# A change to a kernel

A Trainium2 kernel in raw Bass. Each change is traced through the code before it is run; then its result is given, and at the end why.

## The inputs

From the reference program:

~~~python
kernel_name = 'mk_prb_d1_jaxref_r8_92d24f'
~~~

The reference program's inputs, by name, type and shape:

~~~text
L0_attn_x: float32 [2, 1024, 128]
L0_attn_in_proj_w: float32 [4, 384, 128]
L0_attn_in_proj_b: float32 [4, 384]
L0_attn_out_proj_w: float32 [4, 128, 128]
L0_attn_out_proj_b: float32 [4, 128]
L0_attn_ffn1_w: float32 [4, 512, 128]
L0_attn_ffn1_b: float32 [4, 512]
L0_attn_ffn2_w: float32 [4, 128, 512]
L0_attn_ffn2_b: float32 [4, 128]
L0_attn_ln1_w: float32 [4, 128]
L0_attn_ln1_b: float32 [4, 128]
L0_attn_ln2_w: float32 [4, 128]
L0_attn_ln2_b: float32 [4, 128]
L0_attn_final_w: float32 [128]
L0_attn_final_b: float32 [128]
L0_ffn_router_w: float32 [128, 8]
L0_ffn_router_b: float32 [8]
L0_ffn_w1: float32 [8, 128, 512]
L0_ffn_b1: float32 [8, 512]
L0_ffn_w2: float32 [8, 512, 128]
L0_ffn_b2: float32 [8, 128]
~~~

## The kernel

This version passes the check below. Parts that the changes do not touch are left out, as marked.

~~~python
from contextlib import ExitStack
import concourse.bass as bass
from concourse import mybir
# ... lines 4 to 10 stand in the diff
ds = bass.ds
B, T, D, L, H, F, E = 2, 1024, 128, 4, 16, 512, 8
P = 128
HD = D // H
NT = B * T // P
# ... lines 16 to 18 left out
FT = F // P
ROWS = 64
EPS = 1e-5
QSCALE = float(HD) ** -0.5
TILES = 40
GROUP = 4
RANKS = 2 * NT
# ... lines 26 to 46 left out
CHUNKS = (("X", 0), ("X", 1), ("E", 0), ("E", 1))
# ... lines 48 to 78 left out
END = [((), k, c) for k, c in
       [("wo", 0), ("wo", 1), ("ln2", 0), ("ln2", 1)] + [("h", (k, f)) for k in (0, 1) for f in range(FT)]
       + [("y", 0), ("y", 1)]]
END_BANK = (0, 1, 2, 3, 4, 5, 6, 7, 0, 1, 2, 3, 4, 5)
END_AFTER = (0,) * 4 + (4,) * 8 + (12, 12)
def number(contents, kind, which):
    return [e[1:] for e in contents].index((kind, which))
# ... lines 86 to 95 left out
def gelus_before(b, f):
    if f is None:
        return 0
    return 1 + 7 * f if b == 1 else 5 + 7 * f
def group_of(k, b, f):
# ... lines 101 to 107 stand in the diff
        def sem(name):
            return ctx.enter_context(nc.semaphore(name))
        def dram(name, shape, dt=F32):
            return nc.dram_tensor(name, shape, dt, kind="Internal").ap()
        PS = ctx.enter_context(nc.psum_tensor("PS", [P, 8, 512], F32))
# ... lines 113 to 117 left out
        xs = dram("xs", [TILES * P, D])
        ys = dram("ys", [TILES * P, D])
        idf = sb("idf", [P, P])
        idb = sb("idb", [P, P], BF16)
        io8 = sb("io8", [P, E])
        mk1 = sb("mk1", [P, 2, P], BF16)
# ... lines 124 to 135 stand in the diff
        wR = sb("wR", [P, 2, D])
# ... lines 137 to 144 stand in the diff
        xin = sb("xin", [P, NT, D])
        xr = sb("xr", [P, NT, D])
        both = sb("both", [P, 2, NT, D])
        xe = both[:, 1, :, :]
        xc = sb("xc", [P, NT, D])
# ... lines 150 to 154 left out
        lg = sb("lg", [P, NT, E])
        v8 = sb("v8", [P, NT, E])
        i8 = sb("i8", [P, NT, E], U32)
        i8f = sb("i8f", [P, NT, E])
        gd = sb("gd", [P, NT])
        ge = sb("ge", [P, NT])
        g1 = sb("g1", [P, NT])
        g2 = sb("g2", [P, NT])
        eq = sb("eq", [P, E, RANKS])
        cum = sb("cum", [P, E, RANKS])
        lg3 = sb("lg3", [P, E, RANKS])[:, :, :]
        turns = sb("turns", [P, TILES, E])[:, :, :]
        ne = sb("ne", [P, E])
        te = sb("te", [P, E])
        ti = sb("ti", [P, E])
        off = sb("off", [P, E])
# ... lines 171 to 177 stand in the diff
        parts = sb("parts", [P, 3, 2, T], BF16)
        vsb = sb("vsb", [P, UN, TB, G * HD])
# ... lines 180 to 186 left out
        mrow = sb("mrow", [G * 3, 2, T], BF16)
        PR = sb("PR", [P, 4, 2, 512])
# ... lines 189 to 197 stand in the diff
        S = {n: sem(n) for n in names}
        c_ldl = [sem(f"c_ldl{i}") for i in range(2)]
# ... lines 200 to 212 left out
        kcov = kcon.bitcast(BF16)
        qcov = qcon.bitcast(BF16)
# ... lines 215 to 220 left out
        MISC = PS[:, 7, :]
        TURN = MISC.bitcast(BF16)[0:3 * G, 0:512]
        x0 = both[:, 0, :, :].rearrange("p t d -> p (t d)")
        xsv = xs.rearrange("(g t p) d -> g p t d", t=GROUP, p=P)
        ysv = ys.rearrange("(g t p) d -> g p t d", t=GROUP, p=P)
        def wait_apart(eng, semaphore, value):
            eng.wait_ge(semaphore, value)
            eng.sem_inc(passed, 1)
# ... lines 229 to 231 left out
        def _(sp):
            for h in range(2):
                sp.dma_start(xin[:, TB * h:TB * h + TB, :], xv[:, TB * h:TB * h + TB, :]).then_inc(S["c_x"], 16)
# ... lines 235 to 246 stand in the diff
                sp.dma_start(wA[:, :], cA[ds(q, 1), :, :].rearrange("l p n -> (l p) n")).then_inc(S["c_wA"], 16)
                sp.dma_start(wV[:, :], rA[ds(q, 1), 0, :].to_broadcast([P, D])).then_inc(S["c_wA"], 16)
# ... lines 249 to 262 stand in the diff
            weights_A(0)
            sp.wait_ge(S["c_const"], 16 * 13)
            sp.dma_start(xs.rearrange("(t p) d -> p t d", p=P), zero[:, :].unsqueeze(1).to_broadcast([P, TILES, D]))\
                .then_inc(S["c_zero"], 16)
            for b in range(B):
                for dst, src in ((kfill, kcov), (qfill, qcov)):
                    sp.dma_start(dst[b, :, 6:8, :], src).then_inc(S["c_con"], 16)
            sp.wait_ge(S["c_con"], 64)
# ... lines 271 to 275 left out
            def staging(m, row, c, parts_of):
                cols = slice(512 * c, 512 * c + 512)
                for part in parts_of:
                    wait_apart(sp, S[("s_hi", "s_mid", "s_lo")[part]], m + 1)
                    for s, dst in ((0, qfill), (1, kfill)):
                        for blocks in (Q_PARTS, K_PARTS)[s][part]:
                            n = len(range(8)[blocks])
                            sp.dma_start(dst[row, :, blocks, cols],
                                         parts[:, part, s, cols].unsqueeze(1).to_broadcast([P, n, 512]))\
                                .then_inc(c_stg[row][c], 16)
            def minus_max(n, par, half):
                wait_apart(sp, S["s_taken"], n + 1)
# ... lines 288 to 312 left out
            def reciprocals_in(f, row):
                wait_apart(sp, c_rec[row], 16 * f + 16)
                sp.dma_start(rT[:, row, :], orec[half_heads(row), :].unsqueeze(1).to_broadcast([H, HD, T]))\
# ... lines 316 to 318 left out
            def phase(p, b, f, q, base, contents):
# ... lines 320 to 322 left out
                for j in range(PH):
                    U, u, par = PH * p + j, PH * b + j, j % 2
                    minus_max(base + number(contents, "turn%d" % j, 1), par, 1)
                    if j == 0 and f is not None:
                        reciprocals_out(p, row)
                        if b == 1:
                            wait_apart(sp, S["s_taken"], base)
# ... lines 330 to 335 stand in the diff
                    outputs(u, U, 0)
# ... lines 337 to 349 stand in the diff
                        for half in range(2):
                            wait_apart(sp, S["s_s2"], 24 * U + (8, 24)[half])
                            if j == 2:
                                wait_apart(sp, c_stg[row][half], STG * (q + 1))
# ... lines 354 to 360 stand in the diff
            for c in range(2):
                staging(c, 0, c, (0, 1, 2))
# ... lines 363 to 366 left out
            minus_max(number(START, "turn0", 0), 0, 0)
            phase(0, 0, None, 0, len(START), FIRST_PLAN)
            with sp.Fori(0, L - 1, 1) as l:
                phase(2 * l + 1, 1, l, l + 1, odd_base(l), ODD_PLAN)
                phase(2 * l + 2, 0, l, l + 1, even_base(l), EVEN_PLAN)
            phase(7, 1, L - 1, None, odd_base(L - 1), LAST_PLAN)
            sums_in(8, L - 1, 1)
            reciprocals_out(8, 1)
            reciprocals_in(L - 1, 1)
            for row in range(B):
                for c in range(2):
                    sp.wait_ge(S["s_fin"], 3 * (2 * row + c) + 3)
                    sp.dma_start(ov[:, half_tiles(row, c), :], xc[:, half_tiles(row, c), :]).then_inc(S["c_out"], 16)
            sp.wait_ge(S["c_out"], 64)
        @block.gpsimd
        def _(pool):
            pool.memset(mhalf[:, :], -0.5).then_inc(S["s_ms"], 1)
            pool.memset(vbuf[:, :, :, :, :], 1.0).then_inc(S["s_ms"], 1)
            pool.memset(mx[:, :, :, :, :], -3.0e38).then_inc(S["s_ms"], 1)
            pool.wait_ge(S["s_ms"], 3)
# ... lines 387 to 399 left out
            def add_bias(which, idx, row, c, src=xr):
                pool.wait_ge(S["s_lnxc"], idx + 1)
                tiles = xr[:, half_tiles(row, c), :]
                pool.tensor_tensor(tiles, src[:, half_tiles(row, c), :], wR[:, which:which + 1, :].to_broadcast([P, 4, D]), ALU.add)\
# ... lines 404 to 407 left out
            def max_parts(U, par, half):
                n = 2 * U + half
                tiles = slice(4 * half, 4 * half + 4)
                wait_apart(pool, S["s_negm"], n + 1)
                pool.tensor_copy(mp[:, par, tiles, :, 0], negm[:, par, tiles, :]).then_inc(S["s_mpool"], 1)
                pool.wait_ge(S["s_mpool"], 4 * n + 1)
                pool.tensor_tensor(mres[:, par, tiles, :], negm[:, par, tiles, :], mp[:, par, tiles, :, 0],
                                   ALU.subtract).then_inc(S["s_mpool"], 1)
                wait_apart(pool, S["s_mpool"], 4 * n + 2)
                pool.tensor_copy(mp[:, par, tiles, :, 1], mres[:, par, tiles, :]).then_inc(S["s_mpool"], 1)
                pool.wait_ge(S["s_mpool"], 4 * n + 3)
                pool.tensor_tensor(mp[:, par, tiles, :, 2], mres[:, par, tiles, :], mp[:, par, tiles, :, 1],
                                   ALU.subtract).then_inc(S["s_mpool"], 1)
            def scatter(first, last):
# ... lines 422 to 427 stand in the diff
                                            in_offset=bass.IndirectOffsetOnAxis(ap=slot[:, k:k + 1], axis=0))\
                        .then_inc(S["c_both"], 16)
            def combine(row, c):
                tiles = half_tiles(row, c)
                n = 4 * (2 * row + c)
                for k, g in enumerate((g1, g2)):
                    pool.tensor_tensor(both[:, k, tiles, :], both[:, k, tiles, :],
                                       g[:, tiles].unsqueeze(2).to_broadcast([P, 4, D]), ALU.mult).then_inc(S["s_both"], 1)
                for k in range(2):
                    wait_apart(pool, S["s_both"], n + 2 + k)
                    pool.tensor_tensor(xin[:, tiles, :], xin[:, tiles, :], both[:, k, tiles, :], ALU.add)\
                        .then_inc(S["s_both"], 1)
            def phase(p, b, f, q, base, contents):
                row = 1 - b
                for j in range(PH):
# ... lines 443 to 447 left out
                    if j < 3 or q is not None:
                        if j == 3:
                            wait_apart(pool, S["s_taken"], base + number(contents, "v", 1) + 1)
                        wait_apart(pool, S["s_pv"], 12 * U + CR_PV)
# ... lines 452 to 465 stand in the diff
                        gather(16 * j, 16 * j + 16)
                    if q is None and j == 2:
                        wait_apart(pool, S["c_both"], 16 * RANKS)
                        for half in range(4):
                            combine(half // 2, half % 2)
# ... lines 471 to 477 stand in the diff
                        for c in range(2):
                            rstd_of(4 * p + 6 + c, c)
                            if q is not None:
                                if c == 0:
                                    wait_apart(pool, S["c_wA"], 48 * (q + 1))
# ... lines 483 to 495 left out
            pool.wait_ge(S["s_taken"], number(START, "v", 1) + 1)
            values(0, 0)
            pool.wait_ge(S["c_wA"], 48)
# ... lines 499 to 502 left out
            with pool.Fori(0, L - 1, 1) as l:
                phase(2 * l + 1, 1, l, l + 1, odd_base(l), ODD_PLAN)
                phase(2 * l + 2, 0, l, l + 1, even_base(l), EVEN_PLAN)
            phase(7, 1, L - 1, None, odd_base(L - 1), LAST_PLAN)
# ... lines 507 to 512 left out
        @block.scalar
        def _(act):
            act.sem_inc(S["s_exp"], CR_EXP)
# ... lines 516 to 522 stand in the diff
            def x0_out(k):
                act.wait_ge(S["s_lnT"], k + 1)
                act.activation(x0[:, 512 * k:512 * k + 512], PS[:, k, :], ACT.Copy).then_inc(S["s_lnev"], 1)
            def turn_out(n, U, par, half):
                act.wait_ge(S["s_full"], n + 1)
                act.activation(mrow[:, par, 512 * half:512 * half + 512], TURN, ACT.Copy).then_inc(S["s_taken"], 1)
            def h_out(n, k, f, b):
                act.wait_ge(S["s_full"], n + 1)
                act.activation(hb[:, HBUF[k], f, :], MISC, ACT.Identity, bias=wF[:, 2 * F + f:2 * F + f + 1])\
                    .then_inc(S["s_taken"], 1)
            def xt_out(n):
                act.wait_ge(S["s_full"], n + 1)
                act.activation(xGT[:, :], MISC, ACT.Copy).then_inc(S["s_taken"], 1)
            def gelu(chunk, taken):
                act.wait_ge(S["s_taken"], taken)
                act.activation(hb[:, HBUF[chunk], :, :], hb[:, HBUF[chunk], :, :], ACT.Gelu).then_inc(S["s_gelu"], 1)
            def split_hi(m, row, c, taken):
                cols = slice(512 * c, 512 * c + 512)
                act.wait_ge(S["s_taken"], taken)
# ... lines 542 to 554 left out
            def sums_out(U, qh):
# ... lines 556 to 558 left out
                act.activation(osb[:, qh, :], PS[:, 4, :], ACT.Copy).then_inc(S["s_oev"], 1)
# ... lines 560 to 602 left out
            act.wait_ge(S["s_gd"], 1)
            act.activation(ge[:, :], gd[:, :], ACT.Exp).then_inc(S["s_ge"], 1)
# ... lines 605 to 612 left out
            for c in range(2):
                n = number(END, "ln2", c)
                norm_out(base + n, 2, L - 1, 1, c, END_BANK[n])
            for k in (0, 1):
                gelu(k, base + number(END, "h", (k, 3)) + 1)
        @block.tensor
        def _(pe):
            pe.sem_inc(S["s_pv"], CR_PV)
            def taken(n):
                if not (isinstance(n, int) and n == 0):
                    pe.wait_ge(S["s_taken"], n)
            def turn(n, U, par, half):
                pe.wait_ge(S["s_mpool"], 4 * (2 * U + half) + 4)
                taken(n)
# ... lines 627 to 630 left out
            def norm_turn(n, idx, row, c, bank=7):
                pe.wait_ge(S["s_lnxc"], idx + 1)
                taken(n)
                for t in range(4):
# ... lines 635 to 661 stand in the diff
                        last = pe.matmul(PS[:, bank, P * j:P * j + P], hb[:, HBUF[k], m, P * j:P * j + P],
# ... lines 663 to 673 stand in the diff
                    last = pe.matmul(PS[:, bank, P * t:P * t + P], OT[:, row, P * (4 * c + t):P * (4 * c + t) + P],
                                     wB[:, 0:D], start=True, stop=True)
                last.then_inc(S["s_full"], 1)
            def project(n, s, q, row, c, bank=7):
                if s == 0:
                    wait_apart(pe, S["c_wA"], 48 * (q + 1))
                taken(n)
                if s < 2:
                    last = pe.matmul(PS[:, bank, :], wA[:, D * s:D * s + D], xnT[:, row, 512 * c:512 * c + 512],
                                     start=True, stop=True)
                else:
                    for t in range(4):
                        last = pe.matmul(PS[:, bank, P * t:P * t + P], xnT[:, row, P * (4 * c + t):P * (4 * c + t) + P],
                                         wA[:, 2 * D:3 * D], start=True, stop=True)
# ... lines 688 to 724 left out
            def p2_values(U, par, t):
# ... lines 726 to 731 left out
                for h in range(G):
                    last = pe.matmul(PS[32 * h:32 * h + 32, 4, q0 - 512 * qh:512], vbuf[:, par, kt, h, :],
# ... lines 734 to 736 left out
            def phase(p, b, f, q, base, contents):
                row = 1 - b
                g0 = gelus_before(b, f)
                done = chunks_of(b, f, q)
                for j in range(PH):
                    U, par, nth = PH * p + j, j % 2, 2 * p + j // 2
                    more = j < 3 or q is not None
                    for s in range(SLOTS):
# ... lines 745 to 747 left out
                        for n, (spots, kind, which) in enumerate(contents):
                            if (j, s) in spots:
                                if kind[:4] == "turn" and which == 1:
                                    turn(base + n, U, par, 1)
                                if kind[:4] == "turn" and which == 0:
                                    turn(base + n, U + 1, 1 - par, 0)
# ... lines 754 to 760 stand in the diff
                                    norm_turn(base + n, 4 * p + 4 + which, row, which)
                                if kind == "ln1":
                                    norm_turn(base + n, 4 * p + 6 + which, row, which)
                                if kind in ("q", "k", "v"):
                                    project(base + n, "qkv".index(kind), q, row, which)
# ... lines 766 to 772 stand in the diff
                            p2_values(U - 1, 1 - par, JOBN - 1)
                        if s % 2 == 1 and s >= 3:
                            p2_values(U, par, s // 2 - 1)
            pe.wait_ge(S["c_const"], 16 * 13)
            for n, (_, kind, c) in enumerate(START):
                if kind == "ln1":
                    norm_turn(START_AFTER[n], 2 + c, 0, c, START_BANK[n])
                if kind in ("q", "k", "v"):
                    project(START_AFTER[n], "qkv".index(kind), 0, 0, c, START_BANK[n])
            for k in range(4):
                pe.wait_ge(S["s_lnxc"], (1, 2, 5, 6)[k])
                for t in range(4):
                    last = pe.transpose(PS[:, k, P * t:P * t + P], xe[:, 4 * k + t, :], idf[:, :])
                last.then_inc(S["s_lnT"], 1)
            pe.wait_ge(S["s_lnev"], 4)
            for t in range(NT):
                last = pe.matmul(PS[:, 4, E * t:E * t + E], x0[:, P * t:P * t + P], rw[:, :], start=True, stop=True)
            last.then_inc(S["s_lgp"], 1)
            pe.wait_ge(S["s_taken"], 8)
            for k in range(P1N):
                p1_step(0, 0, 0, 0, k, first=True)
                if k == 8:
                    pe.wait_ge(S["s_g"], 3)
                    pe.matmul(PS[:, 0, 0:E * RANKS], tri[:, :], eq[:, :, :].rearrange("p e k -> p (e k)"), start=True, stop=True)
                    pe.matmul(PS[:, 1, 0:E * RANKS], ones[:, 0:P], eq[:, :, :].rearrange("p e k -> p (e k)"),
                              start=True, stop=True).then_inc(S["s_rank"], 1)
                if k == 20:
                    turn(number(START, "turn0", 0), 0, 0, 0)
            pe.wait_ge(S["s_route"], 1)
            phase(0, 0, None, 0, len(START), FIRST_PLAN)
            with pe.Fori(0, L - 1, 1) as l:
                phase(2 * l + 1, 1, l, l + 1, odd_base(l), ODD_PLAN)
                phase(2 * l + 2, 0, l, l + 1, even_base(l), EVEN_PLAN)
            phase(7, 1, L - 1, None, odd_base(L - 1), LAST_PLAN)
            p2_values(L * UN - 1, 1, JOBN - 1)
            base = odd_base(L - 1) + len(LAST_PLAN)
            for n, (_, kind, which) in enumerate(END):
                after, bank = base + END_AFTER[n], END_BANK[n]
                if n == 0:
                    pe.wait_ge(S["s_oev"], 2 * L * UN + CR_OEV)
                    pe.wait_ge(S["s_p1m"], L * UN * P1N)
                if kind == "wo":
                    attention_out(after, 14 + which, L - 1, 1, which, bank)
# ... lines 816 to 825 stand in the diff
                dve.sem_inc(c_o[qh], ODMA)
                dve.sem_inc(c_od[qh], 16)
# ... lines 828 to 836 left out
            def ln_var(idx, c):
                dve.wait_ge(S["s_lnag"], idx + 1)
                dve.tensor_scalar(ve[:, c, :], mv[:, c, :, 1], EPS, None, ALU.add).then_inc(S["s_lnve"], 1)
# ... lines 840 to 843 left out
            def ln_apply(idx, row, c, src, dst, tiles=(0, 1, 2, 3)):
                if tiles[0] == 0:
                    dve.wait_ge(S["s_lnrs"], idx + 1)
                for t in tiles:
                    tile = TB * row + 4 * c + t
                    last = dve.tensor_scalar(dst[:, tile, :], src[:, tile, :], mv[:, c, t, 0:1],
                                             rstd[:, c, t:t + 1], ALU.subtract, ALU.mult)
                if tiles[-1] == 3:
                    last.then_inc(S["s_lnxc"], 1)
            def h_out(n, k, f, b, bank):
                dve.wait_ge(S["s_full"], n + 1)
                if CHUNKS[k][0] == "X":
                    dve.tensor_scalar(hb[:, HBUF[k], f, :], PS[:, bank, :], wF[:, 2 * F + f:2 * F + f + 1], None, ALU.add)\
                        .then_inc(S["s_taken"], 1)
# ... lines 858 to 871 stand in the diff
                    tiles = xr[:, half_tiles(row, c), :]
                    last = dve.tensor_tensor(tiles, PS[:, bank, :].rearrange("p (t d) -> p t d", t=4), tiles, ALU.add)
                last.then_inc(S["s_taken"], 1)
            def wo_out(n, biases, row, c, bank):
                wait_apart(dve, S["s_bias"], biases)
                dve.wait_ge(S["s_full"], n + 1)
                tiles = xr[:, half_tiles(row, c), :]
                dve.tensor_tensor(tiles, PS[:, bank, :].rearrange("p (t d) -> p t d", t=4), tiles, ALU.add)\
                    .then_inc(S["s_taken"], 1)
            def qk_out(n, s, row, c, bank):
                dve.wait_ge(S["s_full"], n + 1)
                dve.tensor_scalar(x32[:, row, s, 512 * c:512 * c + 512], PS[:, bank, :], wA[:, 3 * D + 2 + s:3 * D + 3 + s],
                                  QSCALE if s == 0 else 1.0, ALU.add, ALU.mult).then_inc(S["s_taken"], 1)
            def v_out(n, row, c, bank):
                dve.wait_ge(S["s_full"], n + 1)
                dve.tensor_tensor(vsb[:, 4 * row:4 * row + 4, 4 * c:4 * c + 4, :].rearrange("p g k e -> p k g e"),
                                  PS[:, bank, :].rearrange("p (k g e) -> p k g e", k=4, g=4),
                                  wV[:, :].rearrange("p (o g e) -> p o g e", o=1, g=4).to_broadcast([P, 4, 4, G * HD]),
                                  ALU.add).then_inc(S["s_taken"], 1)
            def out_of_bank(n, kind, which, g, biases, b, row, bank=7):
# ... lines 892 to 909 left out
            def final(row, c, idx):
                dve.wait_ge(S["s_lnxc"], idx + 1)
                o = xc[:, half_tiles(row, c), :]
                dve.wait_ge(S["s_both"], 4 * (2 * row + c) + 4)
# ... lines 914 to 918 left out
            def maximum(U, par, k):
# ... lines 920 to 924 left out
                if k == P1L - 1 or k == P1N - 1:
                    tiles = slice(0, 4) if k == P1L - 1 else slice(4, 8)
# ... lines 927 to 929 left out
            def ln_step(idx, row, c, first, now, ready, src=xr):
                (j, k), (j0, s0) = now, first
                if (j, k) == (j0, 2 * s0 + 1):
                    if ready is not None:
                        wait_apart(dve, S["s_taken"], ready)
# ... lines 935 to 970 left out
            dve.wait_ge(S["c_x"], 16 * 2)
# ... lines 972 to 984 left out
            for c in range(2):
                ln_apply(4 + c, 1, c, xin, xe)
# ... lines 987 to 993 stand in the diff
            last.then_inc(S["s_v8"], 1)
            dve.wait_ge(S["s_v8"], 1)
            dve.tensor_tensor(gd[:, :], v8[:, :, 1], v8[:, :, 0], ALU.subtract).then_inc(S["s_gd"], 1)
            for t in range(NT):
                last = dve.max_index(i8[:, t, :], v8[:, t, :], lg[:, t, :])
            last.then_inc(S["s_i8"], 1)
            dve.wait_ge(S["s_i8"], 1)
            dve.tensor_copy(i8f[:, :, :], i8[:, :, :]).then_inc(S["s_g"], 1)
            dve.wait_ge(S["s_g"], 1)
            for k in range(2):
                dve.tensor_tensor(eq[:, :, NT * k:NT * k + NT], io8[:, :].unsqueeze(2).to_broadcast([P, E, NT]),
                                  i8f[:, :, k].unsqueeze(1).to_broadcast([P, E, NT]), ALU.is_equal).then_inc(S["s_g"], 1)
            dve.wait_ge(S["s_ge"], 1)
            dve.tensor_scalar(gd[:, :], ge[:, :], 1.0, None, ALU.add).then_inc(S["s_g"], 1)
            dve.wait_ge(S["s_g"], 4)
            dve.reciprocal(g1[:, :], gd[:, :]).then_inc(S["s_g"], 1)
            dve.wait_ge(S["s_g"], 5)
            dve.tensor_tensor(g2[:, :], ge[:, :], g1[:, :], ALU.mult).then_inc(S["s_g"], 1)
            before_rank = PS[:, 0, 0:E * RANKS].rearrange("p (e k) -> p e k", e=E)
            totals = PS[:, 1, 0:E * RANKS].rearrange("p (e k) -> p e k", e=E)
            def routing(step):
                if step == 0:
                    dve.wait_ge(S["s_rank"], 1)
                    dve.tensor_tensor_scan(cum[:, :, :].rearrange("p e k -> p (e k)"), ones[:, :], PS[:, 1, 0:E * RANKS], 0.0,
                                           ALU.mult, ALU.add).then_inc(S["s_g"], 1)
                    dve.tensor_reduce(ne[:, :], totals, AXX, ALU.add).then_inc(S["s_g"], 1)
                    dve.wait_ge(S["s_g"], 8)
                    dve.tensor_tensor(lg3, ne[:, :].unsqueeze(2).to_broadcast([P, E, RANKS]),
                                      bound[:, :].unsqueeze(1).to_broadcast([P, E, RANKS]), ALU.is_gt).then_inc(S["s_g"], 1)
                    dve.wait_ge(S["s_g"], 9)
                    dve.tensor_reduce(te[:, :], lg3, AXX, ALU.add).then_inc(S["s_g"], 1)
                    dve.wait_ge(S["s_g"], 10)
                    dve.tensor_tensor_scan(ti[:, :], ones[:, 0:E], te[:, :], 0.0, ALU.mult, ALU.add).then_inc(S["s_g"], 1)
                    dve.wait_ge(S["s_g"], 11)
                    dve.tensor_tensor(te[:, :], ti[:, :], te[:, :], ALU.subtract).then_inc(S["s_g"], 1)
                    dve.wait_ge(S["s_g"], 12)
                    dve.scalar_tensor_tensor(out=off[:, :], in0=te[:, :], scalar=float(P), in1=ne[:, :],
                                             op0=ALU.mult, op1=ALU.add).then_inc(S["s_g"], 1)
                    dve.wait_ge(S["s_g"], 13)
                    dve.tensor_tensor(off[:, :], off[:, :], cum[:, :, RANKS - 1], ALU.subtract).then_inc(S["s_g"], 1)
                if step == 1:
                    dve.tensor_tensor(cum[:, :, :], cum[:, :, :], totals, ALU.subtract).then_inc(S["s_g"], 1)
                    dve.wait_ge(S["s_g"], 15)
                    dve.tensor_tensor(cum[:, :, :], cum[:, :, :], before_rank, ALU.add).then_inc(S["s_g"], 1)
                    dve.wait_ge(S["s_g"], 16)
                    dve.tensor_tensor(cum[:, :, :], cum[:, :, :], off[:, :].unsqueeze(2).to_broadcast([P, E, RANKS]),
                                      ALU.add).then_inc(S["s_g"], 1)
                if step == 2:
                    dve.wait_ge(S["s_g"], 17)
                    dve.tensor_tensor(cum[:, :, :], cum[:, :, :], eq[:, :, :], ALU.mult).then_inc(S["s_g"], 1)
                    dve.wait_ge(S["s_g"], 18)
                    dve.tensor_reduce(slotf[:, :], cum[:, :, :].rearrange("p e k -> p k e"), AXX, ALU.add).then_inc(S["s_g"], 1)
                    dve.wait_ge(S["s_g"], 19)
# ... lines 1047 to 1057 stand in the diff
                if k in (10, 16, 22, 28):
                    routing((k - 10) // 6)
            phase(0, 0, None, 0, len(START), FIRST_PLAN)
            with dve.Fori(0, L - 1, 1) as l:
                phase(2 * l + 1, 1, l, l + 1, odd_base(l), ODD_PLAN)
                phase(2 * l + 2, 0, l, l + 1, even_base(l), EVEN_PLAN)
            phase(7, 1, L - 1, None, odd_base(L - 1), LAST_PLAN)
            base = odd_base(L - 1) + len(LAST_PLAN)
            for n, (_, kind, which) in enumerate(END):
                if (kind, which) == ("wo", 0):
                    reciprocals(L - 1, 1)
                    for c in range(2):
                        normalise(L - 1, 1, c)
                out_of_bank(base + n, kind, which, 0, 4 * 7 + 2, 1, 1, END_BANK[n])
                if (kind, which) == ("wo", 1):
                    for c in range(2):
                        dve.wait_ge(S["s_taken"], base + number(END, "wo", c) + 1)
# ... lines 1075 to 1077 left out
            for c in range(2):
                dve.wait_ge(S["s_taken"], base + number(END, "y", c) + 1)
# ... lines 1080 to 1083 left out
def bf16_bits(a):
    import numpy as np
    w = np.ascontiguousarray(a, np.float32).view(np.uint32).astype(np.uint64)
    return ((w + 0x7FFF + ((w >> 16) & 1)) >> 16).astype(np.uint16)
def bf16_parts(a, n=3):
    import numpy as np
    out = []
    r = np.asarray(a, np.float64)
    for _ in range(n):
        bits = bf16_bits(r)
        out.append(bits)
        r = r - (bits.astype(np.uint32) << 16).view(np.float32).astype(np.float64)
    return out
def constants():
    import numpy as np
    one = bf16_bits(1.0)
    pos = np.arange(P)
    m1 = np.where((pos % ROWS)[:, None, None] + ROWS * np.arange(2)[None, :, None] > pos[None, None, :], -1.0e30, 0.0)
# ... lines 1102 to 1108 stand in the diff
    for h in range(H):
        pos = slopes[h].astype(np.float64) * np.arange(T)
        for i, part in enumerate(bf16_parts(pos)):
            kcon[h, i, 0] = part
        for i, part in enumerate(bf16_parts(-pos)):
            qcon[h, i, 1] = part
        qcon[h, 0:3, 0] = one
        kcon[h, 0:3, 1] = one
        kcon[h, 3:6, 1] = one
    return dict(ident=np.eye(P, dtype=np.float32), identb=bf16_bits(np.eye(P)),
                iota=np.tile(np.arange(E, dtype=np.float32), (P, 1)),
                m1=bf16_bits(m1), m2=bf16_bits(m2), route=route,
                kcon=kcon.reshape(H * 8, 2, T), qcon=qcon.reshape(H * 8, 2, T))
def kernel(**inputs):
    import numpy as _np
# ... lines 1124 to 1126 left out
    a = {k.replace("L0_attn_", "a_").replace("L0_ffn_", "m_"): _np.asarray(v) for k, v in inputs.items()}
    cat = _np.concatenate
    def col(v):
        return v[..., None]
    def tiles(w):
        n = w.shape[0]
        return w.reshape(n, FT, P, D).transpose(0, 2, 1, 3).reshape(n, P, FT * D)
    bi = a["a_in_proj_b"]
    layout = dict(
        x=a["a_x"],
        cA=cat([a["a_in_proj_w"].transpose(0, 2, 1), col(a["a_ln1_w"]), col(a["a_ln1_b"]),
                col(bi[:, 0:D]), col(bi[:, D:2 * D])], axis=2),
        rA=_np.stack([bi[:, 2 * D:], a["a_out_proj_b"], a["a_ffn2_b"]], axis=1),
# ... lines 1140 to 1148 stand in the diff
    nc = _bacc.Bacc("TRN2", target_bir_lowering=False, num_devices=1)
    arrays, args = {}, {}
    for name, v in layout.items():
        v = _np.ascontiguousarray(v)
        arrays[f"in_{name}"] = v
        args[name] = nc.dram_tensor(f"in_{name}", v.shape, _mybir.dt.from_np(v.dtype), kind="ExternalInput").ap()
    args["out"] = nc.dram_tensor("out_0", (B, T, D), _mybir.dt.float32, kind="ExternalOutput").ap()
    build(nc, **args)
    r = _run(nc, [arrays], core_ids=[0])
    return r.results[0]["out_0"]
~~~

## The check

Each version is built for the chip and then run in the instruction-level simulator with its race detector on. The run must end, and the outputs must be finite and agree with the reference within bounds. A version can fail by a data race, a semaphore race, a deadlock, NaN or inf, wrong values, a read of memory that it has not written, or a refusal by the build. The simulator fills memory that was never written with NaN and refuses most reads of bytes that still belong to an earlier tile. The race detector takes semaphore waits and drains, with what follows from them, as order. Queue order serves between TensorE's matmuls and transposes, except in the row-tile case below; on another engine it does not order a compute instruction's write after an earlier compute instruction's read, whatever the distance. It also counts as data races, when nothing orders them, two engines on one PSUM bank and 32-partition quadrant, reads included; two matmuls from different row tiles of one tiling mode into one bank and quadrant; and two Pool instructions in which different Q7 cores both read or both write the same 16 partitions, the cores being counted from each operand's start partition. A wait on an engine's compute instruction covers its earlier compute instructions. Most reads of SBUF or PSUM bytes last written under another tensor's name are refused, padding included.

## Change 1, to the kernel above

~~~diff
--- before.py
+++ after.py
@@ -4,7 +4,6 @@
 F32 = mybir.dt.float32
 BF16 = mybir.dt.bfloat16
 U32 = mybir.dt.uint32
-I32 = mybir.dt.int32
 ALU = mybir.AluOpType
 ACT = mybir.ActivationFunctionType
 AXX = mybir.AxisListType.X
@@ -101,7 +100,7 @@
     if f is None:
         return 0
     return 3 * f + k - 1 if b == 1 else 3 * f + 3
-def build(nc, x, cA, rA, cB, moe, router_w, rb_b2, fin, ident, identb, iota, m1, m2, route, kcon, qcon, out):
+def build(nc, x, cA, rA, cB, moe1, moe2, router_w, rb, fin, ident, identb, iota, m1, m2, route, kcon, qcon, out):
     with ExitStack() as ctx:
         def sb(name, shape, dt=F32):
             return ctx.enter_context(nc.sbuf_tensor(name, shape, dt))
@@ -124,12 +123,12 @@
         mk2 = sb("mk2", [P, 2, P], BF16)
         mhalf = sb("mhalf", [P, 4])
         rw = sb("rw", [P, E])
-        rb = sb("rb", [P, E])
+        rbb = sb("rbb", [P, E])
         tri = sb("tri", [P, P])
         ones = sb("ones", [P, 2 * P])
         zero = sb("zero", [P, P])
         bound = sb("bound", [P, RANKS])
-        place = sb("place", [P, TILES])
+        place = sb("place", [P, TILES + 1])
         finw = sb("finw", [P, 2, D])
         wA = sb("wA", [P, 3 * D + 4])
         wV = sb("wV", [P, D])
@@ -137,8 +136,8 @@
         wB = sb("wB", [P, D + 2])
         NW = 2 * F + FT
         wF = sb("wF", [P, NW])
-        wG = sb("wG", [P, GROUP, NW])
-        bG = sb("bG", [P, GROUP, D])
+        w1G = sb("w1G", [P, GROUP, F + FT])
+        w2G = sb("w2G", [P, GROUP, F + D])
         xG = sb("xG", [P, GROUP, D])
         xGT = sb("xGT", [P, GROUP * P])
         yG = sb("yG", [P, GROUP, D])
@@ -171,7 +170,8 @@
         slotf = sb("slotf", [P, RANKS])
         slot = sb("slot", [P, RANKS], U32)
         home = sb("home", [P, TILES])
-        expert_of = sb("expert_of", [P, TILES], I32)
+        wrow = sb("wrow", [P, TILES], U32)
+        wsel = sb("wsel", [P, GROUP], U32)
         x32 = sb("x32", [P, B, 2, T])
         OT = x32[:, :, 0, :]
         rT = x32[:, :, 1, :]
@@ -189,9 +189,9 @@
         osb = sb("osb", [P, 2, 512])
         den = sb("den", [P, 2, P])
         hb = sb("hb", [P, 2, FT, 512])
-        names = """c_const c_x c_wA c_wB c_con c_out
+        names = """c_const c_x c_wA c_wB c_wF c_con c_out
             s_lnst s_lnag s_lnve s_lnrs s_lnxc s_lnT s_lnev
-            s_ms s_lgp s_lg s_v8 s_i8 s_gd s_ge s_g s_rank s_route c_zero c_xs c_g c_ys c_both s_both
+            s_ms s_lgp s_lg s_v8 s_i8 s_gd s_ge s_g s_rank s_route c_zero c_xs s_sel c_gx c_g1 c_g2 c_ys c_both s_both
             s_hi s_r s_mid s_lo s_bias s_full s_taken s_gelu
             s_p1 s_p1m s_negm s_mpool s_vb
             s_s2 s_exp s_pv s_oev s_rc s_onT s_fin""".split()
@@ -235,12 +235,12 @@
             for dst, src in ((idf[:, :], ident), (idb[:, :], identb.bitcast(BF16)), (io8[:, :], iota), (mk1[:, :, :], m1.bitcast(BF16)),
                              (mk2[:, :, :], m2.bitcast(BF16)),
                              (rw[:, :], router_w),
-                             (rb[:, :], rb_b2[0:1, 0:E].to_broadcast([P, E])),
+                             (rbb[:, :], rb[:].unsqueeze(0).to_broadcast([P, E])),
                              (tri[:, :], route[:, 0:P]),
                              (ones[:, :], route[:, P:3 * P]),
                              (zero[:, :], route[:, 3 * P:4 * P]),
                              (bound[:, :], route[:, 4 * P:4 * P + RANKS]),
-                             (place[:, :], route[:, 4 * P + RANKS:4 * P + RANKS + TILES]),
+                             (place[:, :], route[:, 4 * P + RANKS:4 * P + RANKS + TILES + 1]),
                              (finw[:, :, :], fin.unsqueeze(0).to_broadcast([P, 2, D]))):
                 sp.dma_start(dst, src).then_inc(S["c_const"], 16)
             def weights_A(q):
@@ -249,14 +249,11 @@
                 sp.dma_start(wR[:, 0, :], rA[ds(q, 1), 1, :].to_broadcast([P, D])).then_inc(S["c_wA"], 16)
             def weights_B(f):
                 sp.dma_start(wB[:, :], cB[ds(f, 1), :, NW:].rearrange("l p n -> (l p) n")).then_inc(S["c_wB"], 16)
-                sp.dma_start(wF[:, :], cB[ds(f, 1), :, 0:NW].rearrange("l p n -> (l p) n")).then_inc(S["c_wB"], 16)
                 sp.dma_start(wR[:, 1, :], rA[ds(f, 1), 2, :].to_broadcast([P, D])).then_inc(S["c_wB"], 16)
-            def group_in(g):
-                for i in range(GROUP):
-                    e = sp.value_load(expert_of[0:1, ds(GROUP * g + i, 1)], min_val=0, max_val=E - 1)
-                    sp.dma_start(wG[:, i, :], moe[ds(e, 1), :, :].rearrange("l p n -> (l p) n")).then_inc(S["c_g"], 16)
-                    sp.dma_start(bG[:, i, :], rb_b2[ds(e + 1, 1), :].to_broadcast([P, D])).then_inc(S["c_g"], 16)
-                sp.dma_start(xG[:, :, :], xsv[ds(g, 1), :, :, :].rearrange("g p t d -> (g p) t d")).then_inc(S["c_g"], 16)
+            def weights_F(f):
+                sp.dma_start(wF[:, :], cB[ds(f, 1), :, 0:NW].rearrange("l p n -> (l p) n")).then_inc(S["c_wF"], 16)
+            def rows_in(g):
+                sp.dma_start(xG[:, :, :], xsv[ds(g, 1), :, :, :].rearrange("g p t d -> (g p) t d")).then_inc(S["c_gx"], 16)
             def group_out(g, taken):
                 wait_apart(sp, S["s_taken"], taken)
                 sp.dma_start(ysv[ds(g, 1), :, :, :].rearrange("g p t d -> (g p) t d"), yG[:, :, :]).then_inc(S["c_ys"], 16)
@@ -330,6 +327,8 @@
                             wait_apart(sp, S["s_bias"], 4 * p)
                             weights_B(f)
                         reciprocals_in(f, row)
+                        if b == 1:
+                            weights_F(f)
                     if j == 2 and q is not None:
                         staging(2 * p + 2, row, 0, (0, 1, 2))
                         staging(2 * p + 3, row, 1, (0, 1, 2))
@@ -337,13 +336,12 @@
                     if j == 0 and q is not None:
                         if f is not None:
                             wait_apart(sp, S["s_taken"], base)
-                            group_in(group_of(2 if b == 1 else 3, b, f))
+                            rows_in(group_of(2 if b == 1 else 3, b, f))
                         if b == 1:
                             weights_A(q)
                     if j == 2 and f is None:
-                        wait_apart(sp, S["s_route"], 1)
                         wait_apart(sp, S["c_xs"], 16 * RANKS)
-                        group_in(0)
+                        rows_in(0)
                     if j < 3 or q is not None:
                         minus_max(base + number(contents, "turn%d" % j, 0), 1 - par, 0)
                     if j < 2 or q is not None:
@@ -354,7 +352,7 @@
                             load((u + 2) % UN, par, (j + 2) % 4, half)
                             if half == 0 and j == 2 and f is not None and b == 1:
                                 group_out(group_of(2, b, f), base + number(contents, "y", 2) + 1)
-                                group_in(group_of(3, b, f))
+                                rows_in(group_of(3, b, f))
                             if half == 0 and j == 3:
                                 group_out(group_of(3, b, f), base + number(contents, "y", 3) + 1)
                     outputs(u, U, 1)
@@ -422,6 +420,23 @@
                 for k in range(first, last):
                     pool.indirect_dma_start(out=xs[:, :], out_offset=bass.IndirectOffsetOnAxis(ap=slot[:, k:k + 1], axis=0),
                                             in_=xe[:, k % NT, :], in_offset=None).then_inc(S["c_xs"], 16)
+            def weights_1(g, taken):
+                if taken is not None:
+                    wait_apart(pool, S["s_taken"], taken)
+                    wait_apart(pool, S["c_g2"], 16 * GROUP * g)
+                pool.tensor_copy(wsel[:, :], wrow[:, ds(GROUP * g, GROUP)]).then_inc(S["s_sel"], 1)
+                wait_apart(pool, S["s_sel"], g + 1)
+                for i in range(GROUP):
+                    pool.indirect_dma_start(out=w1G[:, i, :], out_offset=None, in_=moe1[:, :],
+                                            in_offset=bass.IndirectOffsetOnAxis(ap=wsel[:, i:i + 1], axis=0))\
+                        .then_inc(S["c_g1"], 16)
+            def weights_2(g, taken):
+                if taken is not None:
+                    wait_apart(pool, S["s_taken"], taken)
+                for i in range(GROUP):
+                    pool.indirect_dma_start(out=w2G[:, i, :], out_offset=None, in_=moe2[:, :],
+                                            in_offset=bass.IndirectOffsetOnAxis(ap=wsel[:, i:i + 1], axis=0))\
+                        .then_inc(S["c_g2"], 16)
             def gather(first, last):
                 for k in range(first, last):
                     pool.indirect_dma_start(out=both[:, k // NT, k % NT, :], out_offset=None, in_=ys[:, :],
@@ -452,14 +467,25 @@
                         values((PH * b + j + 1) % UN, 1 - par)
                     if j == 2 and q is not None:
                         split_lo(2 * p + 3, row, 1)
+                    if j == 0 and f is not None and q is not None:
+                        g = group_of(2 if b == 1 else 3, b, f)
+                        weights_1(g, base)
+                        weights_2(g, None)
+                    if j == 3 and b == 1 and q is not None:
+                        weights_2(group_of(3, b, f), base + number(contents, "y", 2) + 1)
                     if j == 0 and f is None:
                         wait_apart(pool, S["s_route"], 1)
                         wait_apart(pool, S["c_zero"], 16)
                         scatter(0, 8)
                     if j < 3 or q is not None:
                         max_parts(U + 1, 1 - par, 0)
+                    if j == 2 and b == 1 and q is not None:
+                        weights_1(group_of(3, b, f), base + number(contents, "h", (2, 3)) + 1)
                     if j == 0 and f is None:
                         scatter(8, 16)
+                    if j == 2 and f is None:
+                        weights_1(0, None)
+                        weights_2(0, None)
                     if q is None and j == 0:
                         wait_apart(pool, S["c_ys"], 16 * (TILES // GROUP))
                     if q is None and j < 2:
@@ -471,7 +497,7 @@
                     if j == 0 and f is not None:
                         for c in range(2):
                             rstd_of(4 * p + 4 + c, c)
-                        wait_apart(pool, S["c_wB"], 48 * (f + 1))
+                        wait_apart(pool, S["c_wB"], 32 * (f + 1))
                         for c in range(2):
                             add_bias(1, 4 * p + 4 + c, row, c)
                     if j == 1:
@@ -516,7 +542,7 @@
             act.sem_inc(S["s_oev"], CR_OEV)
             def norm_out(n, which, layer, row, c, bank=7):
                 w, at, loaded = ((wA, 3 * D, S["c_wA"]), (wB, D, S["c_wB"]))[which - 1]
-                wait_apart(act, loaded, 48 * (layer + 1))
+                wait_apart(act, loaded, (48, 32)[which - 1] * (layer + 1))
                 act.wait_ge(S["s_full"], n + 1)
                 act.activation(xnT[:, row, 512 * c:512 * c + 512], PS[:, bank, :], ACT.Identity, scale=w[:, at:at + 1],
                                bias=w[:, at + 1:at + 2]).then_inc(S["s_taken"], 1)
@@ -635,27 +661,31 @@
                     last = pe.transpose(PS[:, bank, P * t:P * t + P], xc[:, TB * row + 4 * c + t, :], idf[:, :])
                 last.then_inc(S["s_full"], 1)
             def group_turn(n, g):
-                wait_apart(pe, S["c_g"], 16 * (2 * GROUP + 1) * (g + 1))
+                wait_apart(pe, S["c_gx"], 16 * g + 16)
                 taken(n)
                 for t in range(GROUP):
                     last = pe.transpose(MISC[:, P * t:P * t + P], xG[:, t, :], idf[:, :])
                 last.then_inc(S["s_full"], 1)
-            def h_piece(n, k, i, f, row, bank=7):
+            def h_piece(n, k, i, g, f, row, bank=7):
                 what, c = CHUNKS[k]
                 if what == "X" and f == 0:
-                    wait_apart(pe, S["c_wB"], 48 * (i + 1))
+                    wait_apart(pe, S["c_wF"], 16 * (i + 1))
+                if what == "E" and f == 0:
+                    wait_apart(pe, S["c_g1"], 16 * GROUP * (g + 1))
                 taken(n)
                 if what == "X":
                     last = pe.matmul(PS[:, bank, :], wF[:, P * f:P * f + P], xnT[:, row, 512 * c:512 * c + 512],
                                      start=True, stop=True)
                 else:
                     for m in range(FT):
-                        last = pe.matmul(PS[:, bank, P * m:P * m + P], wG[:, f, P * m:P * m + P], xGT[:, P * f:P * f + P],
+                        last = pe.matmul(PS[:, bank, P * m:P * m + P], w1G[:, f, P * m:P * m + P], xGT[:, P * f:P * f + P],
                                          start=True, stop=True)
                 last.then_inc(S["s_full"], 1)
-            def y_piece(n, k, g, j, bank=7):
+            def y_piece(n, k, gelus, g, j, bank=7):
                 if j == 0:
-                    wait_apart(pe, S["s_gelu"], g + 1)
+                    wait_apart(pe, S["s_gelu"], gelus + 1)
+                    if CHUNKS[k][0] == "E":
+                        wait_apart(pe, S["c_g2"], 16 * GROUP * (g + 1))
                     taken(n)
                 for m in range(FT):
                     if CHUNKS[k][0] == "X":
@@ -663,11 +693,11 @@
                                          wF[:, F + P * m:F + P * m + P], start=(m == 0), stop=(m == FT - 1))
                     else:
                         last = pe.matmul(PS[:, bank, P * j:P * j + P], hb[:, HBUF[k], j, P * m:P * m + P],
-                                         wG[:, j, F + P * m:F + P * m + P], start=(m == 0), stop=(m == FT - 1))
+                                         w2G[:, j, P * m:P * m + P], start=(m == 0), stop=(m == FT - 1))
                 if j == 3:
                     last.then_inc(S["s_full"], 1)
             def attention_out(n, m, f, row, c, bank=7):
-                wait_apart(pe, S["c_wB"], 48 * (f + 1))
+                wait_apart(pe, S["c_wB"], 32 * (f + 1))
                 pe.wait_ge(S["s_onT"], m + 1)
                 taken(n)
                 for t in range(4):
@@ -754,7 +784,7 @@
                                 if kind == "xt":
                                     group_turn(base + n, group_of(which, b, f))
                                 if kind == "h":
-                                    h_piece(base + n, which[0], f, which[1], row)
+                                    h_piece(base + n, which[0], f, group_of(which[0], b, f), which[1], row)
                                 if kind == "wo":
                                     attention_out(base + n, 2 * p - 2 + which, f, row, which)
                                 if kind == "ln2":
@@ -766,7 +796,7 @@
                                 if kind == "y":
                                     for t in range(4):
                                         if spots[t] == (j, s):
-                                            y_piece(base + n, which, g0 + done.index(which), t)
+                                            y_piece(base + n, which, g0 + done.index(which), group_of(which, b, f), t)
                         if more and STEP_AT[2 * s + 1] is not None:
                             p1_step(U + 1, 1 - par, (j + 1) % 4, nth + par, STEP_AT[2 * s + 1])
                         if s == 0 and not (f is None and j == 0):
@@ -816,10 +846,10 @@
                 if kind == "ln2":
                     norm_turn(after, 36 + which, 1, which, bank)
                 if kind == "h":
-                    h_piece(after, which[0], L - 1, which[1], 1, bank)
+                    h_piece(after, which[0], L - 1, 0, which[1], 1, bank)
                 if kind == "y":
                     for j in range(4):
-                        y_piece(after, which, gelus_before(1, L - 1) + 2 + which, j, bank)
+                        y_piece(after, which, gelus_before(1, L - 1) + 2 + which, 0, j, bank)
         @block.vector
         def _(dve):
             for qh in range(2):
@@ -858,14 +888,14 @@
                 else:
                     dve.tensor_tensor(hb[:, HBUF[k], f, :].rearrange("p (m n) -> p m n", m=FT),
                                       PS[:, bank, :].rearrange("p (m n) -> p m n", m=FT),
-                                      wG[:, f, 2 * F:2 * F + FT].unsqueeze(2).to_broadcast([P, FT, P]), ALU.add)\
+                                      w1G[:, f, F:F + FT].unsqueeze(2).to_broadcast([P, FT, P]), ALU.add)\
                         .then_inc(S["s_taken"], 1)
             def y_out(n, k, g, biases, row, bank):
                 what, c = CHUNKS[k]
                 if what == "E":
                     wait_apart(dve, S["c_ys"], 16 * g)
                     dve.wait_ge(S["s_full"], n + 1)
-                    last = dve.tensor_tensor(yG[:, :, :], PS[:, bank, :].rearrange("p (t d) -> p t d", t=4), bG[:, :, :], ALU.add)
+                    last = dve.tensor_tensor(yG[:, :, :], PS[:, bank, :].rearrange("p (t d) -> p t d", t=4), w2G[:, :, F:F + D], ALU.add)
                 else:
                     wait_apart(dve, S["s_bias"], biases + c + 1)
                     dve.wait_ge(S["s_full"], n + 1)
@@ -987,7 +1017,7 @@
             dve.wait_ge(S["c_const"], 16 * 13)
             dve.wait_ge(S["s_lgp"], 1)
             dve.tensor_tensor(lg[:, :, :], PS[:, 4, 0:NT * E].rearrange("p (t e) -> p t e", e=E),
-                              rb[:, :].unsqueeze(1).to_broadcast([P, NT, E]), ALU.add).then_inc(S["s_lg"], 1)
+                              rbb[:, :].unsqueeze(1).to_broadcast([P, NT, E]), ALU.add).then_inc(S["s_lg"], 1)
             dve.wait_ge(S["s_lg"], 1)
             for t in range(NT):
                 last = dve.max(v8[:, t, :], lg[:, t, :])
@@ -1047,11 +1077,13 @@
                     dve.tensor_copy(slot[:, :], slotf[:, :]).then_inc(S["s_g"], 1)
                 if step == 3:
                     dve.tensor_tensor(turns, ti[:, :].unsqueeze(1).to_broadcast([P, TILES, E]),
-                                      place[:, :].unsqueeze(2).to_broadcast([P, TILES, E]), ALU.is_le).then_inc(S["s_g"], 1)
+                                      place[:, 0:TILES].unsqueeze(2).to_broadcast([P, TILES, E]), ALU.is_le).then_inc(S["s_g"], 1)
                     dve.wait_ge(S["s_g"], 21)
                     dve.tensor_reduce(home[:, :], turns, AXX, ALU.add).then_inc(S["s_g"], 1)
                     dve.wait_ge(S["s_g"], 22)
-                    dve.tensor_scalar(expert_of[:, :], home[:, :], float(E - 1), None, ALU.min).then_inc(S["s_route"], 1)
+                    dve.tensor_scalar(home[:, :], home[:, :], float(E - 1), float(P), ALU.min, ALU.mult).then_inc(S["s_g"], 1)
+                    dve.wait_ge(S["s_g"], 23)
+                    dve.tensor_scalar(wrow[:, :], home[:, :], place[:, TILES:TILES + 1], None, ALU.add).then_inc(S["s_route"], 1)
             dve.wait_ge(S["s_ms"], 3)
             for k in range(P1N):
                 maximum(0, 0, k)
@@ -1102,7 +1134,7 @@
     m2 = np.where(pos[None, None, :] > (pos % ROWS)[:, None, None] + ROWS * np.arange(2)[None, :, None], -1.0e30, 0.0)
     pos = np.arange(P)
     route = np.concatenate([np.where(pos[:, None] < pos[None, :], 1.0, 0.0), np.ones((P, 2 * P)), np.zeros((P, P)),
-                            np.tile(P * np.arange(RANKS), (P, 1)), np.tile(np.arange(TILES), (P, 1))], axis=1).astype(np.float32)
+                            np.tile(P * np.arange(RANKS), (P, 1)), np.tile(np.arange(TILES), (P, 1)), pos[:, None]], axis=1).astype(np.float32)
     kcon = np.zeros((H, 8, 2, T), np.uint16)
     qcon = np.zeros((H, 8, 2, T), np.uint16)
     slopes = (2.0 ** (-0.5 * np.arange(1, H + 1))).astype(np.float32)
@@ -1140,9 +1172,10 @@
         cB=cat([a["a_ffn1_w"].transpose(0, 2, 1), tiles(a["a_ffn2_w"].transpose(0, 2, 1)),
                 a["a_ffn1_b"].reshape(L, FT, P).transpose(0, 2, 1),
                 a["a_out_proj_w"].transpose(0, 2, 1), col(a["a_ln2_w"]), col(a["a_ln2_b"])], axis=2),
-        moe=cat([a["m_w1"], tiles(a["m_w2"]), a["m_b1"].reshape(E, FT, P).transpose(0, 2, 1)], axis=2),
+        moe1=cat([a["m_w1"], a["m_b1"].reshape(E, FT, P).transpose(0, 2, 1)], axis=2).reshape(E * P, F + FT),
+        moe2=cat([tiles(a["m_w2"]), _np.repeat(a["m_b2"][:, None], P, 1)], axis=2).reshape(E * P, F + D),
         router_w=a["m_router_w"],
-        rb_b2=cat([_np.pad(a["m_router_b"], (0, D - E))[None], a["m_b2"]], axis=0),
+        rb=a["m_router_b"],
         fin=_np.stack([a["a_final_w"], a["a_final_b"]]),
     )
     layout.update(constants())
~~~

### Trace

1. Hunks in order.
- `I32` goes. The `build` arguments become `moe1, moe2, rb`.
- SBUF: `rb` becomes `rbb`, `place` gains a column, `wG`/`bG` become `w1G` [P,4,516] and `w2G` [P,4,640], and `expert_of` becomes `wrow` and `wsel`.
- Semaphores: `c_g` goes; `c_wF s_sel c_gx c_g1 c_g2` come.
- SP: `weights_B` has two DMAs, `weights_F` one. `rows_in` loads only `xG`, and the `s_route` wait goes.
- Pool: `weights_1` and `weights_2` gather expert weights through `wsel`, at j 0, 2 and 3.
- `c_wB` waits go from 48 to 32 in `add_bias`, `norm_out` and `attention_out`.
- PE: `group_turn`, `h_piece` and `y_piece` get new waits and operands.
- DVE: both bias operands change, and routing step 3 gets an extra operation.
- Host: `route` gets a column; `moe1`, `moe2` and `rb` are laid out.

2. Space. Old words per partition: 4·1028 + 4·128 = 4624. New: 4·516 + 4·640 = 4624. `wrow` replaces `expert_of` at 40 words; `wsel` adds 4 words and `place` 1. Growth is tens of bytes with padding, and the total cannot be formed from the printed lines. Four more semaphores is minor.

3. Host layout against row index. `moe1` row e·128+p holds `m_w1[e,p,:]` and then four biases, 516 wide. `moe2` row e·128+p holds `tiles(m_w2)`, FT·D = 512 wide, then `b2[e]` repeated over P, 640 wide. The readers take `w1G[:, f, F:F+FT]` and `w2G[:, :, F:F+D]`, widths 4 and [4,128], which match. `rb` is one-dimensional; `unsqueeze(0).to_broadcast([P,E])` gives [128,8].

4. Routing. Does the s_g count hold? The eq writes reach 3, gd 4, g1 5, g2 6, scan 7, ne 8, then 9 to 13, off 14, cum 15 to 17, multiply 18, slotf 19, slot 20, turns 21, home 22. The new scaling waits 22 and raises 23; `wrow` waits 23 and raises `s_route`. The largest value is 7·128+127 = 1023, exact in fp32, converted to U32. `home` is updated in place at identical addresses. `place[:, TILES:TILES+1]` is a legal fp32 [P,1] scalar, filled by the widened constant DMA before the 16·13 wait; there are still 13 DMAs.

5. Group numbers. Phase 0 gives 0; odd phase f gives 3f+1 and 3f+2; even gives 3f+3. For f=0: 1, 2, 3. For f=2: 7, 8, 9. Ten groups match TILES/GROUP, and `ds(4g,4)` ends at column 40. `s_sel` rises once per `weights_1`, in that order, so waiting g+1 is exact.

6. Does a rewrite of `wsel` overtake an offset read? Group 1: Pool waits `s_taken` base, then `c_g2` ≥ 64. The first-half gathers also read `wsel`; their completion was waited by PE (`c_g1` ≥ 64) before `h` of group 0, whose evacuation is below base. Group 2: taken h(2,3)+1 covers `c_g1` ≥ 128, and `c_g2` ≥ 128 covers both earlier second loads. Group 3: `c_g2` ≥ 192, whose third load was issued at j=3 of the odd phase. The copy to the gather is closed by `wait_apart(pool, S["s_sel"], g + 1)`. Pool queue order is not relied on.

7. Weight buffers. `w1G` is read by PE in `h_piece` and by DVE in the E branch of `h_out`. The group 2 overwrite waits for h(2,3)+1, and in-phase bank 7 pieces are taken one by one through `taken(n)`, so all four are finished. `w2G` is read by `y_piece` and `y_out`; its overwrite waits for y(2)+1, which DVE raises after reading the bias. Groups 1 and 3 come after base, which includes the last y. Group 0 has no earlier reader. `weights_2(g, None)` directly follows `weights_1(g, base)`, so that base wait also covers it.

8. Can mixed increments meet a weight wait? PE waits 64(g+1) on each stream. Group g+1 is issued on `c_g1` only after h of g was taken, and on `c_g2` only after y of g was taken. Each threshold therefore needs every DMA of its group, and the next group cannot fill it. `c_gx` is one DMA per group; SP issues the next after base or y(2), later than the xt evacuation.

9. Removal of SP's `s_route` wait. SP no longer reads expert numbers. `xG` still waits `c_xs` at 16·32, and Pool scatters only after `s_route`. Pool reads `wrow` at j=2 of phase 0, after its own `s_route` wait at j=0.

10. `wF`. The last old readers are X pieces of the previous even phase. SP's `wait_apart(sp, S["s_taken"], base)` at j=0 precedes `weights_F`. PE waits `c_wF` ≥ 16(i+1) at piece 0 of each X chunk, and the bias readers follow `s_full`. At the end i=3 needs 64, from four odd phases. `c_wB` has two DMAs per layer, so 32(f+1) fits in all printed waits. A `c_wB` wait in omitted lines is not visible.

11. Progress. Phase 1, j=0: in `weights_1`, before the `wsel` copy, Pool waits only for earlier phase pieces and an earlier `c_g2`. At j=2 it finishes `max_parts(U+1, ..., 0)`, then waits h(2,3). Could h(2,3) need a later Pool action? SP already stops in j=2 for y(2) before `outputs(u, U, 1)` and unit 3's second-half minus-max, so h(2,3) belongs early. Piece h(3,0) comes after that SP `rows_in`, while Pool's `weights_1` needs the next unit's first-half maxima from DVE. The slot numbers in ODD_PLAN are left out, so this margin is not provable.

12. At j=3 Pool waits v(1), `s_pv` 12U+CR_PV, then y(2), and then starts `weights_2`. If y(3) began on PE before v(1) or before slot 0's last values job, PE would wait `c_g2` and the two would block each other. SP collects y(3) in j=3 after `s_s2` 24U+8, and Pool needs v(1) at the start of j=3, which suggests v(1) is earlier. The plan itself is not printed. Phase 0 issues group 0 at j=2, and its result leaves at j=3.

13. Operands. Pool `tensor_copy` is SBUF U32 to U32, with values below 1024, and the index is read within each core's own partitions. Indirect DMAs from Pool are allowed; each offset is [P,1] and the source is a DRAM row of destination width, no cast. The PE operands are fp32 as before, and the DVE additions take only one PSUM input.

14. Weighing. No printed fault was found. The riskiest new access is the rewrite of `wsel` under outstanding gathers, closed by `wait_apart(pool, S["c_g2"], 16 * GROUP * g)` together with the taken wait. The remaining risk is a deadlock from hidden slot positions at j=2 or j=3, or an unseen `c_wB` count. The forecast is a pass.

Verdict before the run: it passes the check (chance of passing: 77 in 100).

### Result

The version passed the check. It also gave the right result on a Trainium2 chip.

## Why change 1 passed

A near version failed with a data race:

~~~text
RaceCondition: Single-core race (core 0)
WRITE(wsel) without proper synchronization with prior op READ(wsel) that updates c_g2 to 80, but this WRITE only waited on c_g2 >= 64.
Prior Instruction I-1453 :  PL DMACopy out=[dt.float32@w2G_set:[[2560, 128], [1, 640]]] in=[dt.float32@in_moe2_set:[[640, 1024], [1, 640]], dt.uint32@wsel_set:[[4, 128], [1, 1]], R[Pool_last_index_1451]] queue=qPoolDynamic mode=Copy oob_is_err=True cce_op=AluOpType.bypass single_packet=False ant_dge_precooked=False  update:S[c_g2]+=16
Current Instruction I-1643 :  PL TensorCopy out=[dt.uint32@wsel_set:[[4, 128], [1, 4]]] in=[dt.uint32@wrow_set:R[Pool_tmp_1648][[40, 128], [1, 4]]]  update:S[s_sel]++1
~~~

From that version to this one:

~~~diff
--- before.py
+++ after.py
@@ -424,4 +424,5 @@
                 if taken is not None:
                     wait_apart(pool, S["s_taken"], taken)
+                    wait_apart(pool, S["c_g2"], 16 * GROUP * g)
                 pool.tensor_copy(wsel[:, :], wrow[:, ds(GROUP * g, GROUP)]).then_inc(S["s_sel"], 1)
                 wait_apart(pool, S["s_sel"], g + 1)
~~~

The riskiest spot is `wsel`, one buffer that serves both gathers. `weights_1` rewrites it with `pool.tensor_copy(wsel[:, :], wrow[:, ds(GROUP * g, GROUP)])`, while earlier `weights_2` DMAs may still be reading their offsets from it.

In an odd phase, group 1 is fetched at j == 0 and group 2's `weights_1` runs at j == 2. It waits for `h` piece (2, 3). That piece proves `c_g1` ≥ 128, since PE waits `16 * GROUP * (g + 1)` on it. It says nothing about group 1's `c_g2`, because PE waits for 128 there only when `y_piece` starts. What stays known is group 0's 64.

The near version lacks `wait_apart(pool, S["c_g2"], 16 * GROUP * g)`. Its message names this gap: DMACopy I-1453 reads `wsel` and brings `c_g2` to 80, and TensorCopy I-1643 writes `wsel` with only 64 waited. The 80 is group 1's first `moe2` gather, and the copy is likely group 2's. With g = 2 the added wait asks for 128, which all four group 1 gathers must supply.

Pool queue order does not help. The message rejects it, and the Trainium skill, in "DMA: Bandwidth & Descriptors", makes the full completion semaphore the ordering an author has. `w1G` and `w2G` are held by the `h` and `y` waits on `s_taken`.

The trace in hindsight. The forecast was right. Step 6 decided it: it separates what `c_g1` proves from what `c_g2` must prove, and gives 64, 128 and 192 for groups 1, 2 and 3. Step 14 names the same line.

One false step, step 1: "`c_wB` waits go from 48 to 32 in `add_bias`". That wait stands in Pool's `phase`, ahead of the `add_bias` calls. The other counts recompute: 4624 words before and after, `s_g` up to 23, row 1023, ten groups.

Steps 11 and 12 rested on left-out slot plans, and step 10 left an unseen `c_wB` count open. The pass settles these for the simulator, and the correct chip run showed no hang there.

To carry over. When one small offset buffer feeds two sets of indirect DMAs that complete on different semaphores, check that its next rewrite is ordered after the full count of both, directly or, as with `c_g1` here, through another engine's wait. A consumer of the first set's data says nothing about the reads of a second set issued after it.
